# A change to a kernel

A Trainium2 kernel in raw Bass. Each change is traced through the code before it is run; then its result is given, and at the end why.

## The inputs

The reference program's inputs, by name, type and shape:

~~~text
x: float32 [128, 128, 128]
adj: float32 [128, 128, 128]
nodemask: float32 [128, 128]
L0_gnn_W1: float32 [5, 128, 256]
L0_gnn_b1: float32 [5, 256]
L0_gnn_W2: float32 [5, 256, 128]
L0_gnn_b2: float32 [5, 128]
L0_gnn_fusion_w: float32 [5]
L0_ffn_Wg: float32 [8, 128]
L0_ffn_bg: float32 [8]
L0_ffn_W1: float32 [8, 512, 128]
L0_ffn_b1: float32 [8, 512]
L0_ffn_W2: float32 [8, 128, 512]
L0_ffn_b2: float32 [8, 128]
L1_gnn_W: float32 [128, 128]
L1_gnn_b: float32 [128]
L1_ffn_sW1: float32 [128, 128]
L1_ffn_sb1: float32 [128]
L1_ffn_sW2: float32 [128, 128]
L1_ffn_sb2: float32 [128]
L1_ffn_sW3: float32 [128, 128]
L1_ffn_sb3: float32 [128]
L1_ffn_eW1: float32 [4, 128, 128]
L1_ffn_eb1: float32 [4, 128]
L1_ffn_eW2: float32 [4, 128, 64]
L1_ffn_eb2: float32 [4, 64]
L1_ffn_eW3: float32 [4, 64, 128]
L1_ffn_eb3: float32 [4, 128]
L1_ffn_gW: float32 [128, 4]
L1_ffn_gb: float32 [4]
~~~

## The kernel

This version passes the check below. Parts that the changes do not touch are left out, as marked.

~~~python
import numpy as np
import concourse.bass as bass
from concourse import mybir
from contextlib import ExitStack
F32 = mybir.dt.float32
F16 = mybir.dt.float16
F32R = mybir.dt.float32r
I32 = mybir.dt.int32
U16 = mybir.dt.uint16
ALU = mybir.AluOpType
ACT = mybir.ActivationFunctionType
AX = mybir.AxisListType
P = 128
B = 128
N = P
D = P
R = 4
# ... lines 18 to 28 left out
E0 = 8
# ... lines 30 to 32 left out
NT = (2 * B * N + E0 * (TILE - 1)) // TILE
NTP = NT
TB = 8
MB = B // TB
# ... lines 37 to 46 left out
def consts():
    i = np.arange(P)
    ident = np.eye(P, dtype=np.float32)
# ... lines 50 to 54 left out
    before = (i[:, None] < i[None, :]).astype(np.float32)
    b8 = (np.arange(E0)[None, :] < np.arange(E0)[:, None]).astype(np.float32)
    cf = np.concatenate([
# ... lines 58 to 60 left out
        np.broadcast_to(np.arange(P, dtype=np.float32), (P, P)),
        i[:, None].astype(np.float32),
        np.broadcast_to(np.arange(NTP, dtype=np.float32), (P, NTP)),
# ... lines 64 to 67 left out
    ], axis=1)
    ch = np.concatenate([
        before, np.ones((P, P), np.float32),
        np.broadcast_to(np.arange(P, dtype=np.float32), (P, P)),
        np.broadcast_to(np.arange(NCOL, dtype=np.float32), (P, NCOL)),
    ], axis=1).astype(np.float16)
# ... lines 74 to 79 left out
CF_C = CF_J + NTP
CF_Q = CF_C + B
CF_W = CF_Q + E0 + 2
CH_U, CH_1, CH_I, CH_H = 0, P, 2 * P, 3 * P
CH_W = 3 * P + NCOL
def build(nc, x_tok, x_grp, a_grp, w_grp, fus, wg, bg, w_exp, a_t, w_gcn, b_gcn, mask_t,
# ... lines 86 to 90 left out
    top = ExitStack()
    with top:
        def alloc(ctx, name, shape, dt=F32):
            return ctx.enter_context(nc.sbuf_tensor(name, shape, dt))
        def bank(ctx, name, shape, dt=F32):
            return ctx.enter_context(nc.psum_tensor(name, shape, dt))
        def sem(name):
            return top.enter_context(nc.semaphore(name))
# ... lines 99 to 123 left out
        xtok = alloc(top, "xtok", [P, B, D])
        cf = alloc(top, "cf", [P, CF_W])
        ch = alloc(top, "ch", [P, CH_W], F16)
        mhalf = alloc(top, "mhalf", [P, 2 * R])
        ident = cf[:, CF_ID:CF_ID + P]
        pos_i = alloc(top, "pos_i", [P, 2, B], I32)
        prob = alloc(top, "prob", [P, 2, B])
# ... lines 131 to 136 stand in the diff
        wall = alloc(top, "wall", [P, E0, EW])
        wgcn = alloc(top, "wgcn", [P, D])
        bgcn = alloc(top, "bgcn", [P, D])
        maskt = alloc(top, "maskt", [P, B])
        ws = alloc(top, "ws", [P, 3 * P])
        bs = alloc(top, "bs", [P, 2])
        w1 = alloc(top, "w1", [P, E1, P])
        w2 = alloc(top, "w2", [P, E1, P // 2])
        w3 = alloc(top, "w3", [P, 2, D])
        be = alloc(top, "be", [P, E1 + 2])
        vraw = alloc(top, "vraw", [KV, R, D])
        gws = alloc(top, "gws", [P, E1])
        gbs = alloc(top, "gbs", [P, E1])
        selraw = alloc(top, "selraw", [2 * R * E1, R, 2, P])
        lc_loaded = sem("l_consts_loaded")
        NC = 13
# ... lines 153 to 159 stand in the diff
        sel = alloc(early, "sel", [2 * GR, 2 * 32])
        wgt = alloc(early, "wgt", [P, E0])
        bgs = alloc(early, "bgs", [P, E0])
        an = [alloc(early, f"an{p}", [P, 2 * R, N]) for p in range(2)]
# ... lines 164 to 166 left out
        with ExitStack() as ctx:
            RG = 2 * R
            NB = B // RG
# ... lines 170 to 172 left out
            need = [max(min(t for t, (g, b) in enumerate(order)
                            if g == h and (b + 1) * R * GPT[g] >= min(B, RG * (i + 1)))
                        for h in range(len(GROUPS))) for i in range(NB)]
# ... lines 176 to 224 left out
            set_ = sem("g_set")
# ... lines 226 to 273 left out
            with nc.Block() as block:
                @block.sync
                def _(sp):
# ... lines 277 to 305 left out
                    sp.dma_start(cf[:, CF_ID:CF_ID + P], cf_d[:, CF_ID:CF_ID + P]).then_inc(id_loaded, 16)
                    sp.dma_start(fw[:, :], fus).then_inc(c_loaded, 16)
                    load(1)
                    sp.dma_start(cf[:, CF_ID + P:CF_W], cf_d[:, CF_ID + P:CF_W]).then_inc(rest_loaded, 16)
# ... lines 310 to 338 left out
                    for p in range(2):
                        sp.wait_ge(xln_stored[p], 8 * NB + 1)
# ... lines 341 to 343 left out
                def _(pool):
# ... lines 345 to 349 left out
                    def add(j):
# ... lines 351 to 384 left out
                    for k, m in ((1, 4), (2, 2)):
                        pool.wait_ge(deg_ready, NB + k)
                        nc.gpsimd.tensor_tensor(dsum[:, 0:m, :], dsum[:, 0:m, :], dsum[:, m:2 * m, :], ALU.add)\
                          .then_inc(deg_ready, 1)
                    pool.wait_ge(deg_ready, NB + 3)
                    nc.gpsimd.tensor_tensor(deg[:, :], dsum[:, 0, :], dsum[:, 1, :], ALU.add).then_inc(deg_ready, 1)
                    pool.wait_ge(deg_ready, NB + 4)
                @block.scalar
                def _(act):
                    for p in range(2):
                        act.sem_inc(rows_stored[p], 1)
                        act.sem_inc(xln_stored[p], 1)
# ... lines 397 to 440 left out
                def _(pe):
# ... lines 442 to 448 left out
                    pe.wait_ge(set_, 1)
# ... lines 450 to 522 left out
                def _(dve):
                    nc.vector.memset(ones[:, :], 1.0).then_inc(set_, 1)
                    dve.sem_inc(os_ready, 1)
                    def fusion():
# ... lines 527 to 529 left out
                        nc.vector.tensor_scalar(fe[:, :], fw[:, :], fm[:, 0:1], None, ALU.subtract).then_inc(fus_s, 1)
# ... lines 531 to 533 left out
                        nc.vector.reciprocal(fm[:, 2:3], fm[:, 1:2]).then_inc(fus_s, 1)
                        dve.wait_ge(fus_s, 4)
                        nc.vector.tensor_scalar(fw[:, :], fe[:, :], fm[:, 2:3], None, ALU.mult).then_inc(fus_s, 1)
# ... lines 537 to 542 left out
                    dve.sem_inc(lg_ready, 1)
# ... lines 544 to 549 left out
                    for t in TURNS:
# ... lines 551 to 559 left out
                        def step(ins):
                            ins.then_inc(tk, 1)
# ... lines 562 to 565 left out
                        if second:
                            if b % (NB // 2) == 0:
                                dve.wait_ge(x_loaded[b // (NB // 2)], 64)
# ... lines 569 to 591 left out
                        if middle:
                            dve.wait_ge(y_done, t)
                            nc.vector.tensor_tensor(ys[:, :, :], p_y[:, :, :],
                                                    dinv[(t - 1) % GA][:, :].unsqueeze(2).to_broadcast([P, R, D]),
                                                    ALU.mult).then_inc(ys_ready, 1)
# ... lines 597 to 614 left out
                        if middle:
# ... lines 616 to 620 left out
                            nc.vector.tensor_scalar(b2w[q][:, :], wj[q][:, GWID - D:GWID], wb[:, jw:jw + 1],
                                                    None, ALU.mult).then_inc(b2_s, 1)
                        if first:
# ... lines 624 to 631 left out
                            nc.vector.scalar_tensor_tensor(xsb[p][:, :], st[p][:, :, 1], -1.0, dsc[p][:, :],
                                                           ALU.mult, ALU.mult).then_inc(xsb_ready, 1)
                            dve.sem_inc(dinv_s, 1)
                        if back:
                            dve.wait_ge(z_done, t - 1)
                            nc.vector.tensor_tensor(zs[:, :, :], p_z[:, :, :],
                                                    dinv[(t - 2) % GA][:, :].unsqueeze(2).to_broadcast([P, R, D]),
                                                    ALU.mult).then_inc(zs_ready, 1)
# ... lines 640 to 658 left out
                        if back:
                            dve.wait_ge(o_done, t - 1)
                            dve.wait_ge(b2_s, t - 1)
                            for k in range(R):
                                last = nc.vector.scalar_tensor_tensor(os_[p][:, k, :], p_z[:, k, :],
                                                                      wdi[p][:, k:k + 1], b2w[p][:, :],
                                                                      ALU.mult, ALU.add)
                            last.then_inc(os_ready, 1)
                        if search:
                            after(8)
                            step(nc.vector.tensor_tensor(wd[:, :, :], wd[:, :, :], pri, ALU.mult))
                            nc.vector.tensor_tensor(dif[:, RG * c:RG * c + RG], tv[1][:, :], tv[0][:, :],
                                                    ALU.subtract)
                            after(9)
                            step(largest(tv[2], wd))
                        if logits:
                            dve.wait_ge(lg_done, c + 2)
                            dve.wait_ge(tk, TK * c + 8) if search else None
                            nc.vector.tensor_tensor(lt[:, :, :], p_lg.rearrange("p (b e) -> p b e", e=E0),
                                                    bgs[:, :].unsqueeze(1).to_broadcast([P, RG, E0]), ALU.add)\
                              .then_inc(lg_ready, 1)
                        if search:
                            after(10)
                            step(same(m1, wd, tv[2]))
                        if second:
                            dve.wait_ge(groot_done, b + 1)
                            nc.vector.scalar_tensor_tensor(gnb[u][:, :], gst[u][:, :, 1], -1.0, groot[u][:, :],
                                                           ALU.mult, ALU.mult).then_inc(gnb_ready, 1)
                        if search:
                            after(11)
                            step(nc.vector.tensor_tensor(mb[:, RG * c:RG * c + RG, :], m0, m1, ALU.add))
        early.close()
# ... lines 691 to 697 stand in the diff
            b8 = alloc(ctx, "b8", [P, E0, E0])
            base = alloc(ctx, "base", [P, E0])
            base4 = alloc(ctx, "base4", [P, E0], F16)
            end = alloc(ctx, "end", [P, E0])
            totx = alloc(ctx, "totx", [P, 2, 4 * E0], F16)
            bsel = alloc(ctx, "bsel", [P, E0])
            bq = alloc(ctx, "bq", [P, 1])
            win_i = alloc(ctx, "win_i", [P, MB], I32)
            neg_win = alloc(ctx, "neg_win", [P, MB])
            pos_f = alloc(ctx, "pos_f", [P, 2, B])
# ... lines 708 to 723 stand in the diff
            p_rows = [bank(ctx, f"p_rows{p}", [P, 512]) for p in range(2)]
            p_id = bank(ctx, "p_id", [P, 512])
            p_dis = bank(ctx, "p_dis", [P, 512])
            p_win = p_dis[:, 2 * P:2 * P + MB]
            s = sem("s_steps")
            exp_done = sem("s_exp_done")
            tot_done = sem("s_tot_done")
# ... lines 731 to 744 left out
            dis_turned = sem("s_dis_turned")
            deg_safe = sem("s_deg_safe")
            dis_done = sem("s_dis_done")
            with nc.Block() as block:
                @block.gpsimd
                def _(pool):
                    pool.wait_ge(deg_safe, 1)
                    nc.gpsimd.tensor_tensor(dis_g[:, :], deg[:, :], mhalf[:, 0:1].to_broadcast([P, N]), ALU.pow)\
                      .then_inc(dis_done, 1)
                    pool.wait_ge(dis_done, 1)
# ... lines 755 to 765 left out
                def _(act):
                    nc.scalar.activation(dif[:, :], dif[:, :], ACT.Exp).then_inc(exp_done, 1)
# ... lines 768 to 774 stand in the diff
                        nc.scalar.activation(gap[m % 2][:, :], ch[:, CH_H:CH_H + NCOL], ACT.Abs,
                                             bias=neg_win[:, m:m + 1]).then_inc(gap_ready, 1)
                    def hot(m):
                        act.wait_ge(gap_ready, m + 1)
                        last = nc.scalar.activation(oh[:, m, :], gap[m % 2][:, :], ACT.Relu, scale=-1.0, bias=1.0)
                        if m + 2 < MB:
# ... lines 781 to 788 left out
                    for m in range(MB):
# ... lines 790 to 794 left out
                        if m + AHEAD < MB:
                            hot(m + AHEAD)
                @block.tensor
                def _(pe):
# ... lines 799 to 803 left out
                    nc.tensor.matmul(p_cnt[:, 0:E0], ones16, totx[:, 0, 0:E0], start=True, stop=True)\
                      .then_inc(cnt_done, 1)
                    earlier = ch[:, CH_U:CH_U + P].rearrange("p (m t) -> p t m", t=TB)
                    for j in range(4):
                        for h in range(2):
                            last = nc.tensor.matmul(p_win[32 * j:32 * j + 32, :], totx[:, h, :], earlier[:, 2 * j + h, :],
                                                    start=(h == 0), stop=(h == 1))
                    last.then_inc(win_done, 1)
                    half = [slice(h * B // 2, (h + 1) * B // 2) for h in range(2)]
# ... lines 813 to 819 left out
                    for h in range(2):
                        nc.tensor.matmul(p_rank[h][:, :, :], ones16,
                                         base4[:, :].unsqueeze(1).to_broadcast([P, B // 2, E0]),
                                         start=False, stop=True).then_inc(rank_done, 1)
                    def place(m):
                        pe.wait_ge(rows_ready, m + 1)
                        nc.tensor.matmul(p_id[:, 0:NCOL], rows_[m % 2][:, :], oh[:, m, :],
# ... lines 827 to 846 stand in the diff
                    def step(ins):
                        count[0] += 1
                        ins.then_inc(s, 1)
# ... lines 850 to 857 stand in the diff
                            totx[:, h, 2 * E0 * h:2 * E0 * h + 2 * E0].rearrange("p (w e) -> p w e", e=E0),
                            p_tot[:, 0:E0].unsqueeze(1).to_broadcast([P, 2, E0]))
                    last.then_inc(tot_ready, 1)
                    nc.vector.tensor_tensor(tu[:, :, :], p_tot[:, 0:E0].unsqueeze(1).to_broadcast([P, B, E0]),
                                            ch[:, CH_U:CH_U + P].unsqueeze(2).to_broadcast([P, B, E0]), ALU.mult)\
                      .then_inc(tu_ready, 1)
                    dve.wait_ge(cnt_done, 1)
                    step(nc.vector.tensor_scalar(cnt_i[:, :], p_cnt[:, 0:E0], float(TILE - 1), None, ALU.add))
                    step(nc.vector.tensor_single_scalar(cnt_i[:, :], cnt_i[:, :], TILE.bit_length() - 1,
                                                        ALU.logical_shift_right))
                    step(nc.vector.tensor_copy(ntl[:, :], cnt_i[:, :]))
                    step(nc.vector.tensor_tensor(b8[:, :, :], ntl[:, :].unsqueeze(1).to_broadcast([P, E0, E0]),
                                                 cf[:, CF_B8:CF_B8 + E0 * E0].rearrange("p (a b) -> p a b", b=E0),
                                                 ALU.mult))
                    step(nc.vector.tensor_reduce(base[:, :], b8[:, :, :], AX.X, ALU.add))
                    nc.vector.tensor_scalar(base4[:, :], base[:, :], float(TILE // P), None, ALU.mult)\
                      .then_inc(base_ready, 1)
                    step(nc.vector.tensor_tensor(bsel[:, :], base[:, :], cf[:, CF_Q:CF_Q + E0], ALU.mult))
                    nc.vector.tensor_tensor(end[:, :], base[:, :], ntl[:, :], ALU.add)
                    step(nc.vector.tensor_reduce(bq[:, :], bsel[:, :], AX.X, ALU.add))
                    dve.wait_ge(win_done, 1)
                    step(nc.vector.tensor_scalar(win_i[:, :], p_win, bq[:, 0:1], cf[:, CF_Q + E0:CF_Q + E0 + 1],
                                                 ALU.add, ALU.add))
                    step(nc.vector.tensor_single_scalar(win_i[:, :], win_i[:, :], P.bit_length(),
# ... lines 882 to 888 stand in the diff
                            if k == 0:
                                dve.wait_ge(rank_done, h + 1)
                            last = nc.vector.tensor_tensor(wide[:, b, :], mask[k][:, b, :], p_rank[h][:, :, :], ALU.mult)
                        step(last)
                        step(nc.vector.tensor_reduce(pos_f[:, k, :], wide[:, :, :], AX.X, ALU.add))
                    step(nc.vector.tensor_copy(pos_i[:, :, :], pos_f[:, :, :]))
                    nc.vector.tensor_single_scalar(lo_i[:, :, :], pos_i[:, :, :], P - 1, ALU.bitwise_and)
                    step(nc.vector.tensor_scalar(par_i[:, :, :], pos_i[:, :, :], P.bit_length() - 1, 1,
                                                 ALU.logical_shift_right, ALU.bitwise_and))
# ... lines 898 to 924 stand in the diff
                            last = nc.vector.tensor_tensor(
                                lc[m % 2][:, k, :, :].rearrange("p t (a d) -> p t a d", d=2),
                                iota.unsqueeze(1).to_broadcast([P, TB, P // 2, 2]),
# ... lines 928 to 944 stand in the diff
                                                 ALU.add, ALU.max))
        lgp.close()
        with ExitStack() as ctx:
# ... lines 948 to 953 left out
            hr = [alloc(ctx, f"ehr{k}", [P, W]) for k in range(2)]
            hh = alloc(ctx, "ehh", [P, HC, W], F32R)
# ... lines 956 to 962 stand in the diff
            p_yo = bank(ctx, "p_eyo", [P, R, D])
            cols1 = lambda c: slice(c * P, (c + 1) * P)
            cols2 = lambda c: slice(H0 + c * D, H0 + (c + 1) * D)
# ... lines 966 to 972 stand in the diff
            h_done = sem("e_h_done")
            hr_ready = sem("e_hr_ready")
# ... lines 975 to 977 left out
            y_done = sem("e_y_done")
            yt_ready = sem("e_yt_ready")
# ... lines 980 to 985 stand in the diff
                    dst = y_d.rearrange("(t p) d -> p t d", p=P)
                    for j in range(NTP):
# ... lines 988 to 990 left out
                    for p in range(2):
                        sp.wait_ge(stored[p], 16 * ((NTP + 1 - p) // 2) + 1)
# ... lines 993 to 1005 stand in the diff
                    for j in range(2, NTP):
                        pool.wait_ge(x_done, j - 1)
# ... lines 1008 to 1098 left out
                def _(dve):
                    dve.sem_inc(stored[0], 1)
                    dve.sem_inc(stored[1], 1)
                    dve.sem_inc(hl_ready, 2)
                    def take(j, p, w, half, ready):
# ... lines 1104 to 1106 left out
                        nc.vector.tensor_tensor(wl[p][:, cols], w[:, cols], wh[p][:, cols].bitcast(F32),
                                                ALU.subtract).then_inc(ready, 1)
                    def of_tile(j):
                        e = dve.value_load(texp[0:1, bass.ds(j, 1)], min_val=0, max_val=E0 - 1)
                        return wall[:, bass.ds(e, 1), :].rearrange("p a w -> p (a w)")
# ... lines 1112 to 1114 left out
                    def x_lo(j, p):
                        dve.wait_ge(xh_ready, j + 1)
                        nc.vector.tensor_tensor(xl[p][:, :], p_x[:, :, :].rearrange("p r d -> p (r d)"),
                                                xh[p][:, :].bitcast(F32), ALU.subtract).then_inc(xl_ready, 1)
                    def h_lo(j, c):
                        dve.wait_ge(hh_ready, HC * j + c + 1)
                        nc.vector.tensor_tensor(hl[:, c, :], hr[c % 2][:, :], hh[:, c, :].bitcast(F32), ALU.subtract)\
                          .then_inc(hl_ready, 1)
                    def rows(j, p):
                        dve.wait_ge(y_done, j + 1)
                        nc.vector.tensor_scalar(yt[p][:, :], p_y[p][:, :], bc[p][:, HC:HC + 1], None,
                                                ALU.add).then_inc(yt_ready, 1)
                    def turn(i, p, after, before):
# ... lines 1128 to 1139 left out
                            x_lo(j + 1, q)
                        h_lo(j, 2)
# ... lines 1142 to 1151 stand in the diff
                    rows(NTP - 1, (NTP - 1) % 2)
        with ExitStack() as ctx:
            NB = B // R
# ... lines 1155 to 1157 left out
            cwd = alloc(ctx, "cwd", [2 * R * E1, R, P], F32R)
            wg1 = alloc(ctx, "wg1", [P, D])
# ... lines 1160 to 1166 stand in the diff
            rd = alloc(ctx, "rd", [P, R])
            nbm = alloc(ctx, "nbm", [P, R])
# ... lines 1169 to 1194 left out
            set_ = sem("l_set")
            v_s = sem("l_v_s")
            sum_done = sem("l_sum_done")
# ... lines 1198 to 1204 stand in the diff
            root_done = [sem(f"l_root_done{k}") for k in range(2)]
            nb_ready = [sem(f"l_nb_ready{k}") for k in range(2)]
# ... lines 1207 to 1223 left out
            exp_done = sem("l_exp_done")
# ... lines 1225 to 1236 left out
            with nc.Block() as block:
                @block.sync
                def _(sp):
                    def load(j, p):
                        sp.dma_start(at[p][:, :, :], a_t[:, bass.ds(R * j, R), :]).then_inc(a_loaded[p], 16)
                    def body(i, p, complete, norm, aggregate, hidden, finish):
# ... lines 1243 to 1247 left out
                        if finish:
                            sp.wait_ge(out_ready, j - 2)
                            sp.dma_start(out.rearrange("b n d -> n b d")[:, bass.ds(R * (j - 4), R), :],
                                         outx[p][:, :, :]).then_inc(stored[p], 16)
                    turns5(sp, NB, body)
                    for p in range(2):
                        sp.wait_ge(stored[p], 8 * NB + 1)
                @block.gpsimd
                def _(pool):
                    def rows(j, p, c, ks):
# ... lines 1258 to 1264 stand in the diff
                        nc.gpsimd.tensor_tensor(root[k][:, :], pre[k][:, :], mhalf[:, 0:R], ALU.pow)\
                          .then_inc(root_done[k], 1)
                    def body(i, p, complete, norm, aggregate, hidden, finish):
                        j = i + p
# ... lines 1269 to 1275 stand in the diff
                            rows(j + 1, q, 0, range(R))
                        if complete:
                            roots(j + 1, 0)
                        early = R // 2 if isinstance(j, int) and j <= 2 else R
                        if more:
                            rows(j + 1, q, 1, range(early))
                        if norm:
# ... lines 1283 to 1289 stand in the diff
                @block.scalar
                def _(act):
                    act.sem_inc(stored[0], 1)
                    act.sem_inc(stored[1], 1)
                    act.wait_ge(set_, 2)
# ... lines 1295 to 1297 left out
                    def normalise(b, k, scale):
                        act.wait_ge(nb_ready[k], b + 1)
                        act.sem_inc(passed, 1)
                        for r in range(R):
                            last = nc.scalar.activation(
                                xn[k][:, r, :], xtok[:, bass.ds(R * b + r, 1), :].rearrange("p a d -> p (a d)"),
                                ACT.Identity, scale=scale[:, r:r + 1], bias=nb[k][:, r:r + 1])
                        last.then_inc(xn_ready[k], 1)
                    def body(i, p, complete, norm, aggregate, hidden, finish):
# ... lines 1307 to 1322 left out
                        if aggregate:
                            act.wait_ge(hl_done, j - 1)
                            act.sem_inc(passed, 1)
# ... lines 1326 to 1335 left out
                        if hidden:
                            relu(c, 1, he[1][:, :], be[:, 1:2])
                            act.wait_ge(d_ready, 2 * j - 5)
                            nc.scalar.activation(sm[1][:, :, :], sm[1][:, :, :], ACT.Exp).then_inc(exp_done, 1)
                        if norm:
                            normalise(j - 1, 0, rd)
                        if hidden:
# ... lines 1343 to 1345 left out
                            nc.scalar.activation(sv[4][:, :], sv[4][:, :], ACT.Exp).then_inc(exp_done, 1)
# ... lines 1347 to 1352 left out
                def _(pe):
# ... lines 1354 to 1375 left out
                    def body(i, p, complete, norm, aggregate, hidden, finish):
# ... lines 1377 to 1410 left out
                        if finish:
                            pe.wait_ge(cw_ready, j - 3)
                            nc.tensor.transpose(p_ta[:, 0, :],
                                                cws[:, :, :, :].rearrange("p c r e -> p (c r e)").bitcast(F32),
                                                ident).then_inc(ct_done, 1)
# ... lines 1416 to 1445 left out
                    pe.wait_ge(set_, 5)
                    turns5(pe, NB, body)
                @block.vector
                def _(dve):
# ... lines 1450 to 1458 stand in the diff
                    nc.vector.tensor_copy(cwt[:, :], outx[1][0:KV, 0, :])
                    nc.vector.tensor_copy(cws[:, :, :, :].rearrange("p c r e -> p (c r e)"), outx[0][:, 0, :])\
                      .then_inc(set_, 1)
# ... lines 1462 to 1465 left out
                    nc.vector.tensor_tensor(dm[:, :], dis[:, :], maskt[:, :], ALU.mult)
                    nc.vector.tensor_copy(vout[:, :, :], vraw[:, :, :]).then_inc(v_s, 1)
                    dve.wait_ge(v_s, 2)
                    for a, b in ((32, 64), (96, 97)):
                        hi = vout[a:b, :, :].bitcast(F32)
                        nc.vector.tensor_tensor(vout[a:b, :, :], vraw[a:b, :, :], hi, ALU.subtract)\
                          .then_inc(set_, 1)
                    dve.wait_ge(sum_done, 1)
                    nc.vector.tensor_tensor(wg1[:, :], bgcn[:, :], p_out[:, 0, :], ALU.subtract).then_inc(v_s, 1)
                    dve.wait_ge(v_s, 3)
                    nc.vector.scalar_tensor_tensor(wg1[:, :], wg1[:, :], 1.0 / D, wgcn[:, :], ALU.mult, ALU.add)\
                      .then_inc(set_, 1)
# ... lines 1478 to 1480 left out
                    nc.vector.tensor_tensor(w1l[:, 0:E1, :], w1[:, :, :], w1h[:, 0:E1, :].bitcast(F32), ALU.subtract)
                    nc.vector.tensor_tensor(w1l[:, E1, :], ws[:, 0:P], w1h[:, E1, :].bitcast(F32), ALU.subtract)\
                      .then_inc(set_, 1)
                    pri = cf[:, CF_PRI + E0 - E1:CF_PRI + E0].unsqueeze(1).to_broadcast([P, R, E1])
                    over = lambda v: v[:, :].unsqueeze(2).to_broadcast([P, R, E1])
                    row = lambda b, r: xtok[:, bass.ds(R * b + r, 1), :].rearrange("p a d -> p (a d)")
# ... lines 1487 to 1492 left out
                    def body(i, p, complete, norm, aggregate, hidden, finish):
# ... lines 1494 to 1501 left out
                        def choice(k, r):
                            ins = nc.vector.scalar_tensor_tensor(row(j, r), yg[p][:, k, r, :],
# ... lines 1504 to 1515 left out
                        if norm:
# ... lines 1517 to 1521 left out
                            dve.sem_inc(passed, 1)
# ... lines 1523 to 1540 left out
                        if finish:
                            dve.wait_ge(ct_done, j - 3)
                            nc.vector.tensor_tensor(cwd[:, :, :],
# ... lines 1544 to 1546 left out
                                                    ALU.mult).then_inc(cwd_ready, 1)
                        if norm:
# ... lines 1549 to 1553 left out
                            nc.vector.scalar_tensor_tensor(nbm[:, :], st[0][:, :, 1], -1.0, rd[:, :],
                                                           ALU.mult, ALU.mult).then_inc(rd_s, 1)
                        if aggregate:
                            dve.wait_ge(gr_ready, j - 1)
                            dve.sem_inc(passed, 1)
                            batch = xtok[:, bass.ds(R * b, R), :]
                            nc.vector.tensor_tensor(batch, batch, gr[:, :, :], ALU.add).then_inc(x3_ready, 1)
# ... lines 1561 to 1564 left out
                        if aggregate:
                            dve.wait_ge(x3_ready, j - 1)
                            dve.sem_inc(passed, 1)
                            stats(b, 1)
                        if hidden:
                            dve.wait_ge(exp_done, 2 * j - 5)
# ... lines 1571 to 1610 left out
                        if aggregate:
                            dve.wait_ge(root_done[1], j - 1)
                            nc.vector.scalar_tensor_tensor(nb[1][:, :], st[1][:, :, 1], -1.0, root[1][:, :],
                                                           ALU.mult, ALU.mult).then_inc(nb_ready[1], 1)
                        if hidden:
# ... lines 1616 to 1619 left out
                            dve.wait_ge(exp_done, 2 * j - 4)
                            router(nc.vector.tensor_scalar(sv[5][:, :], sv[4][:, :], 1.0, None, ALU.add))
                            after(16)
                            nc.vector.reciprocal(sv[5][:, :], sv[5][:, :])
# ... lines 1624 to 1626 left out
                            nc.vector.tensor_tensor(sv[6][:, :], sv[4][:, :], sv[5][:, :], ALU.mult)\
# ... lines 1628 to 1631 left out
                            nc.vector.tensor_tensor(cw[:, :, :], sm[3][:, :, :], sm[5][:, :, :], ALU.add)\
                              .then_inc(cw_s, 1)
                        if finish:
                            dve.wait_ge(out_done, j - 3)
                            dve.wait_ge(stored[p], 8 * i - 31)
                            dve.sem_inc(passed, 1)
                            nc.vector.tensor_tensor(outx[p][:, :, :], xtok[:, bass.ds(R * (j - 4), R), :],
                                                    p_out[:, :, :], ALU.add).then_inc(out_ready, 1)
                        if hidden:
# ... lines 1641 to 1646 left out
                            nc.vector.tensor_tensor(cws[:, 1, :, :], cw[:, :, :], cws[:, 0, :, :].bitcast(F32),
                                                    ALU.subtract).then_inc(cw_ready, 1)
                        if complete:
                            dve.wait_ge(gathered[p], 64 * i + 128)
# ... lines 1651 to 1659 stand in the diff
                                choice(1, r)
                    turns5(dve, NB, body)
def layout(x, adj, nodemask, L0_gnn_W1, L0_gnn_b1, L0_gnn_W2, L0_gnn_b2, L0_gnn_fusion_w, L0_ffn_Wg, L0_ffn_bg,
# ... lines 1663 to 1671 left out
    for g, nodes in enumerate(GROUPS):
        n, per = GN[g], GPT[g]
        for b in range(GB[g]):
            for k in range(R):
                first = (b * R + k) * per
                for s, graph in enumerate(range(first, min(first + per, B))):
                    r = slice(s * n, (s + 1) * n)
                    x_grp[j, r, k, :] = x[graph][nodes]
                    a_grp[j, r, k, r] = adj[graph][np.ix_(nodes, nodes)].T
            w_grp[j] = np.concatenate([
                L0_gnn_W1[g], L0_gnn_W2[g].reshape(2, P, D).transpose(1, 0, 2).reshape(P, 2 * D),
                L0_gnn_b1[g].reshape(2, P).T, every(L0_gnn_b2[g])], axis=1)
# ... lines 1684 to 1689 left out
        np.zeros((P, E0, 1), f)], axis=2)
# ... lines 1691 to 1695 left out
    cf, ch, sel, selp = consts()
# ... lines 1697 to 1720 left out
~~~

## The check

Each version is built for the chip and then run in the instruction-level simulator with its race detector on. The run must end, and the outputs must be finite and agree with the reference within bounds. A version can fail by a data race, a semaphore race, a deadlock, NaN or inf, wrong values, a read of memory that it has not written, or a refusal by the build. The simulator fills memory that was never written with NaN and refuses most reads of bytes that still belong to an earlier tile.

## Change 1, to the kernel above

~~~diff
--- before.py
+++ after.py
@@ -131,6 +131,8 @@
         dis = alloc(top, "dis", [P, B])
         ids = alloc(top, "ids", [P, NCOL], I32)
         texp = alloc(top, "texp", [P, NTP], I32)
+        tex = alloc(top, "tex", [P, NTP])
+        dif = alloc(top, "dif", [P, B])
         x_loaded = [sem("x_loaded_first"), sem("x_loaded_second")]
         half_set = sem("half_set")
         passed = sem("passed")
@@ -153,7 +155,6 @@
         lgp = top.enter_context(ExitStack())
         mask = [alloc(lgp, f"mask{k}", [P, B, E0]) for k in range(2)]
         mb = alloc(lgp, "mb", [P, B, E0], F16)
-        dif = alloc(lgp, "dif", [P, B])
         dsum = alloc(lgp, "deg_sums", [P, 2 * R, N])
         deg = alloc(lgp, "deg", [P, N])
         early = top.enter_context(ExitStack())
@@ -691,7 +692,6 @@
         with ExitStack() as ctx:
             wide = alloc(ctx, "wide", [P, B, E0])
             dis_g = alloc(ctx, "dis_g", [P, N])
-            pm = alloc(ctx, "pm", [P, B])
             tu = alloc(ctx, "tu", [P, B, E0], F16)
             cnt_i = alloc(ctx, "cnt_i", [P, E0], I32)
             ntl = alloc(ctx, "ntl", [P, E0])
@@ -708,16 +708,14 @@
             lo_i = alloc(ctx, "lo_i", [P, 2, B], I32)
             par_i = alloc(ctx, "par_i", [P, 2, B], I32)
             lo2 = alloc(ctx, "lo2", [P, 2, B, 2], F16)
-            par = alloc(ctx, "par", [P, 2, B], F16)
-            val = alloc(ctx, "val", [P, 2, B, E0], F16)
-            mt = alloc(ctx, "mt", [P, 2, B // 2, 2, 4 * E0], F16)
+            part = [alloc(ctx, f"part{w}", [P, 2, B]) for w in range(2)]
+            mt = alloc(ctx, "mt", [P, 2, B // 2, 8 * E0], F16)
             lc = [alloc(ctx, f"lc{p}", [P, 2, TB, P], F16) for p in range(2)]
             rows_ = [alloc(ctx, f"window_rows{p}", [P, P], F16) for p in range(2)]
             gap = [alloc(ctx, f"gap{p}", [P, NCOL], F16) for p in range(2)]
             oh = alloc(ctx, "oh", [P, MB, NCOL], F16)
             idh = alloc(ctx, "idh", [P, NCOL], F16)
             tge = alloc(ctx, "tge", [P, NTP, E0])
-            tex = alloc(ctx, "tex", [P, NTP])
             p_rank = [bank(ctx, f"p_rank{h}", [P, B // 2, E0]) for h in range(2)]
             p_tot = bank(ctx, "p_tot", [P, 512])
             p_cnt = bank(ctx, "p_cnt", [P, 512])
@@ -768,7 +766,7 @@
                     zero = ch[:, CH_I:CH_I + 2 * E0].unsqueeze(1).to_broadcast([P, B // 2, 2 * E0])
                     for k in range(2):
                         for h in range(2):
-                            last = nc.scalar.activation(mt[:, k, :, h, 2 * E0 * (1 - h):2 * E0 * (1 - h) + 2 * E0],
+                            last = nc.scalar.activation(mt[:, k, :, 2 * E0 * (1 + h):2 * E0 * (1 + h) + 2 * E0],
                                                         zero, ACT.Copy, scale=0.0)
                     last.then_inc(pad_ready, 1)
                     def distance(m):
@@ -827,20 +825,21 @@
                                          start=(m == 0), stop=(m == MB - 1)).then_inc(id_done, 1)
                     pe.wait_ge(pad_ready, 1)
                     for m in range(MB):
+                        if m == MB - 1:
+                            pe.wait_ge(dis_done, 1)
+                            nc.tensor.transpose(p_dis[:, 0:N], dis_g[:, :], ident).then_inc(dis_turned, 1)
                         pe.wait_ge(hot_ready, m + 1)
                         for j in range(4):
                             for h in range(2):
                                 for k in range(2):
                                     last = nc.tensor.matmul(p_rows[m % 2][32 * j:32 * j + 32, 0:P],
-                                                            mt[:, k, m * TB // 2 + j, h, :],
+                                                            mt[:, k, m * TB // 2 + j, 4 * E0 * h:4 * E0 * h + 4 * E0],
                                                             lc[m % 2][:, k, 2 * j + h, :],
                                                             start=(h == 0 and k == 0), stop=(h == 1 and k == 1))
                         last.then_inc(rows_done, 1)
                         if m >= 1:
                             place(m - 1)
                     place(MB - 1)
-                    pe.wait_ge(dis_done, 1)
-                    nc.tensor.transpose(p_dis[:, 0:N], dis_g[:, :], ident).then_inc(dis_turned, 1)
                 @block.vector
                 def _(dve):
                     count = [0]
@@ -850,8 +849,6 @@
                         dve.wait_ge(s, count[0])
                     nc.vector.memset(totx[:, :, :], 0.0)
                     nc.vector.tensor_scalar(deg[:, :], deg[:, :], 1.0, 1e-8, ALU.add, ALU.add).then_inc(deg_safe, 1)
-                    code = cf[:, CF_C:CF_C + B].unsqueeze(2).to_broadcast([P, B, E0])
-                    step(nc.vector.tensor_tensor(val[:, 0, :, :], mask[0][:, :, :], code, ALU.mult))
                     dve.wait_ge(tot_done, 1)
                     for h in range(2):
                         last = nc.vector.tensor_copy(
@@ -882,7 +879,6 @@
                                                         ALU.logical_shift_right))
                     nc.vector.tensor_scalar(neg_win[:, :], win_i[:, :], -2.0, cf[:, CF_Q + E0 + 1:CF_Q + E0 + 2],
                                             ALU.mult, ALU.add).then_inc(win_ready, 1)
-                    nc.vector.tensor_tensor(val[:, 1, :, :], mask[1][:, :, :], code, ALU.mult)
                     for k in range(2):
                         for h in range(2):
                             b = slice(h * B // 2, (h + 1) * B // 2)
@@ -898,27 +894,19 @@
                     nc.vector.tensor_copy(lo2[:, :, :, :].rearrange("p k b d -> p (k b) d"),
                                           lo_i[:, :, :].rearrange("p k b -> p (k b)").unsqueeze(2)
                                           .to_broadcast([P, 2 * B, 2]))
-                    step(nc.vector.tensor_copy(par[:, :, :], par_i[:, :, :]))
-                    def part(k, c, w):
-                        a = slice(c * B // 4, (c + 1) * B // 4)
-                        return [mt[:, k, a, h, 2 * E0 * h + E0 * w:2 * E0 * h + E0 * w + E0] for h in range(2)]
-                    def half_(x, k, c, h):
-                        return x[:, k, c * B // 2:(c + 1) * B // 2].rearrange("p (i h) -> p h i", h=2)[:, h, :]
+                    code = cf[:, CF_C:CF_C + B].unsqueeze(1).to_broadcast([P, 2, B])
+                    step(nc.vector.tensor_tensor(part[1][:, :, :], par_i[:, :, :], code, ALU.mult))
+                    step(nc.vector.tensor_tensor(part[0][:, :, :], code, part[1][:, :, :], ALU.subtract))
+                    used = mt[:, :, :, :].rearrange("p k i (q c) -> p k i q c", c=2 * E0)
+                    for w in range(2):
+                        for k in range(2):
+                            nc.vector.tensor_tensor(
+                                used[:, k, :, 0:4:3, E0 * w:E0 * w + E0],
+                                mask[k][:, :, :].rearrange("p (i h) e -> p i h e", h=2),
+                                part[w][:, k, :].rearrange("p (i h) -> p i h", h=2).unsqueeze(3)
+                                .to_broadcast([P, B // 2, 2, E0]), ALU.mult)
                     iota = ch[:, CH_I:CH_I + P].rearrange("p (a d) -> p a d", d=2)
                     for m in range(MB):
-                        if m % (MB // 2) == 0:
-                            c = m // (MB // 2)
-                            v = val[:, :, c * B // 2:(c + 1) * B // 2, :].rearrange("p k (i h) e -> p k h i e", h=2)
-                            for k in range(2):
-                                for h in range(2):
-                                    last = nc.vector.tensor_tensor(
-                                        part(k, c, 1)[h], v[:, k, h, :, :],
-                                        half_(par, k, c, h).unsqueeze(2).to_broadcast([P, B // 4, E0]), ALU.mult)
-                            step(last)
-                            for k in range(2):
-                                for h in range(2):
-                                    nc.vector.tensor_tensor(part(k, c, 0)[h], v[:, k, h, :, :], part(k, c, 1)[h],
-                                                            ALU.subtract)
                         if m >= 2:
                             dve.wait_ge(rows_done, m - 1)
                         for k in range(2):
@@ -928,17 +916,12 @@
                                 lo2[:, k, TB * m:TB * m + TB, :].unsqueeze(2).to_broadcast([P, TB, P // 2, 2]),
                                 ALU.is_equal)
                         last.then_inc(hot_ready, 1)
+                    dve.wait_ge(dis_turned, 1)
+                    nc.vector.tensor_copy(dis[:, :], p_dis[:, 0:N])
                     step(nc.vector.tensor_tensor(tge[:, :, :],
                                                  cf[:, CF_J:CF_J + NTP].unsqueeze(2).to_broadcast([P, NTP, E0]),
                                                  end[:, :].unsqueeze(1).to_broadcast([P, NTP, E0]), ALU.is_ge))
                     step(nc.vector.tensor_reduce(tex[:, :], tge[:, :, :], AX.X, ALU.add))
-                    step(nc.vector.tensor_scalar(texp[:, :], tex[:, :], float(E0 - 1), None, ALU.min))
-                    dve.wait_ge(exp_done, 1)
-                    step(nc.vector.tensor_scalar(pm[:, :], dif[:, :], 1.0, None, ALU.add))
-                    step(nc.vector.reciprocal(prob[:, 0, :], pm[:, :]))
-                    step(nc.vector.tensor_tensor(prob[:, 1, :], dif[:, :], prob[:, 0, :], ALU.mult))
-                    dve.wait_ge(dis_turned, 1)
-                    nc.vector.tensor_copy(dis[:, :], p_dis[:, 0:N])
                     dve.wait_ge(id_done, MB)
                     step(nc.vector.tensor_copy(idh[:, :], p_id[:, 0:NCOL]))
                     step(nc.vector.tensor_scalar(ids[:, :], idh[:, :].bitcast(U16), float(-CODE), 0.0,
@@ -956,7 +939,6 @@
             hl = alloc(ctx, "ehl", [P, HC, W], F32R)
             yt = [alloc(ctx, f"eyt{p}", [P, W]) for p in range(2)]
             yo = [alloc(ctx, f"eyo{p}", [P, R, D]) for p in range(2)]
-            idx = [alloc(ctx, f"eidx{p}", [P, R], I32) for p in range(2)]
             p_x = bank(ctx, "p_ex", [P, R, D])
             p_h = [bank(ctx, f"p_eh{c}", [P, W]) for c in range(HC)]
             p_y = [bank(ctx, f"p_ey{p}", [P, W]) for p in range(2)]
@@ -966,7 +948,6 @@
             w1_ready = sem("e_w1_ready")
             w2_ready = sem("e_w2_ready")
             gathered = pair("e_gathered")
-            idx_ready = sem("e_idx_ready")
             x_done = sem("e_x_done")
             xh_ready = sem("e_xh_ready")
             xl_ready = sem("e_xl_ready")
@@ -980,6 +961,7 @@
             yo_done = sem("e_yo_done")
             yo_ready = sem("e_yo_ready")
             stored = pair("e_stored")
+            set_ = sem("e_set")
             with nc.Block() as block:
                 @block.sync
                 def _(sp):
@@ -993,13 +975,10 @@
                 @block.gpsimd
                 def _(pool):
                     def gather(j, p):
-                        nc.gpsimd.tensor_copy(idx[p][:, :], ids[:, bass.ds(j * R, R)]).then_inc(idx_ready, 1)
-                        pool.wait_ge(idx_ready, j + 1)
-                        pool.sem_inc(passed, 1)
                         for k in range(R):
                             pool.indirect_dma_start(
                                 out=xg[p][:, k, :], out_offset=None, in_=xln_d,
-                                in_offset=bass.IndirectOffsetOnAxis(ap=idx[p][:, k:k + 1], axis=0))\
+                                in_offset=bass.IndirectOffsetOnAxis(ap=ids[:, R * j + k:R * j + k + 1], axis=0))\
                                 .then_inc(gathered[p], 16)
                     gather(0, 0)
                     gather(1, 1)
@@ -1142,10 +1121,17 @@
                         if after and before:
                             take(j + 1, q, w, 1, w2_ready)
                         h_lo(j, 3)
+                    nc.vector.tensor_scalar(texp[:, :], tex[:, :], float(E0 - 1), None, ALU.min).then_inc(set_, 1)
+                    dve.wait_ge(set_, 1)
                     for t in range(2):
                         w = of_tile(t)
                         take_1(t, t, w)
                         take(t, t, w, 1, w2_ready)
+                    nc.vector.tensor_scalar(prob[:, 1, :], dif[:, :], 1.0, None, ALU.add).then_inc(set_, 1)
+                    dve.wait_ge(set_, 2)
+                    nc.vector.reciprocal(prob[:, 0, :], prob[:, 1, :]).then_inc(set_, 1)
+                    dve.wait_ge(set_, 3)
+                    nc.vector.tensor_tensor(prob[:, 1, :], dif[:, :], prob[:, 0, :], ALU.mult)
                     x_lo(0, 0)
                     for j in range(NTP):
                         turn(j - j % 2, j % 2, j < NTP - 1, j >= 1)
@@ -1160,7 +1146,6 @@
             dm = alloc(ctx, "dm", [P, B])
             at = [alloc(ctx, f"at{p}", [P, R, P]) for p in range(2)]
             yg = [alloc(ctx, f"yg{p}", [P, 2, R, D]) for p in range(2)]
-            idx = [alloc(ctx, f"idx{p}", [P, 2, R], I32) for p in range(2)]
             st = [alloc(ctx, f"st_l{k}", [P, R, 3]) for k in range(2)]
             pre = [alloc(ctx, f"pre_l{k}", [P, R]) for k in range(2)]
             root = [alloc(ctx, f"root_l{k}", [P, R]) for k in range(2)]
@@ -1198,7 +1183,6 @@
             cw_s = sem("l_cw_s")
             a_loaded = pair("l_a_loaded")
             gathered = pair("l_gathered")
-            idx_ready = sem("l_idx_ready")
             a_ready = sem("l_a_ready")
             x2_ready = sem("l_x2_ready")
             pre_ready = [sem(f"l_pre_ready{k}") for k in range(2)]
@@ -1258,7 +1242,7 @@
                         for k in ks:
                             pool.indirect_dma_start(
                                 out=yg[p][:, c, k, :], out_offset=None, in_=y_d,
-                                in_offset=bass.IndirectOffsetOnAxis(ap=idx[p][:, c, k:k + 1], axis=0))\
+                                in_offset=bass.IndirectOffsetOnAxis(ap=pos_i[:, c, R * j + k:R * j + k + 1], axis=0))\
                                 .then_inc(gathered[p], 16)
                     def roots(n, k):
                         pool.wait_ge(pre_ready[k], n)
@@ -1269,7 +1253,6 @@
                         q = 1 - p
                         more = complete and not (isinstance(j, int) and j == NB - 1)
                         if more:
-                            pool.wait_ge(idx_ready, j + 2)
                             if norm:
                                 pool.wait_ge(x2_ready, 2 * j)
                             pool.sem_inc(passed, 1)
@@ -1283,7 +1266,6 @@
                             roots(j, 1)
                         if more:
                             rows(j + 1, q, 1, range(early, R))
-                    pool.wait_ge(idx_ready, 1)
                     rows(0, 0, 0, range(R))
                     rows(0, 0, 1, range(R))
                     turns5(pool, NB, body)
@@ -1450,9 +1432,6 @@
                     dve.sem_inc(h_ready, 2)
                     dve.sem_inc(out_ready, 1)
                     dve.sem_inc(rc_ready, 1)
-                    for p in range(2):
-                        last = nc.vector.tensor_copy(idx[p][:, :, :], pos_i[:, :, R * p:R * p + R])
-                        last.then_inc(idx_ready, 1)
                     nc.vector.memset(outx[1][:, 0, :], 1.0)
                     nc.vector.memset(outx[0][:, 0, :], 0.0).then_inc(v_s, 1)
                     dve.wait_ge(v_s, 1)
@@ -1651,9 +1630,6 @@
                             dve.sem_inc(passed, 1)
                             for r in range(R):
                                 choice(0, r)
-                            if not (isinstance(j, int) and j >= NB - 2):
-                                nc.vector.tensor_copy(idx[p][:, :, :], pos_i[:, :, bass.ds(R * (j + 2), R)])\
-                                  .then_inc(idx_ready, 1)
                             dve.wait_ge(x2_ready, 2 * j + 1)
                             dve.sem_inc(passed, 1)
                             for r in range(R):
~~~

### Trace

1. The diff, in order.
- `tex` [P,NTP] and `dif` [P,B] become top allocations; `dif` leaves `lgp`.
- The `s` phase loses `pm`, `par`, `val` and its own `tex`. It gains `part[0..1]` [P,2,B] F32, and `mt` becomes [P,2,B//2,8*E0].
- ScalarE pad slices of `mt` are rewritten.
- TensorE: matmul slices of `mt` change, and the `p_dis` transpose moves into trip m = MB-1.
- VectorE: `val` products go; `part` and four products into `used` come. The `dis` copy moves up; `texp` and `prob` work leaves.
- Expert phase: `idx` and `idx_ready` go, gathers read `ids`, `set_` is added, and `texp` and `prob` are computed here.
- Last phase: `idx` and `idx_ready` go, and gathers read `pos_i`.

2. `mt` layout. E0 = 8, so one row is 64 halves. Old slot h=0 held data in 0..15 and pad in 16..31. Old slot h=1 held pad in 32..47 and data in 48..63. The new pad `2 * E0 * (1 + h)` gives 16..31 and 32..47. `used` splits into q = 0..3 of 16; `0:4:3` picks q = 0 and 3, i.e. 0..15 and 48..63, with `E0 * w` inside. Matmul slices `4 * E0 * h` give 0..31 and 32..63. Every column has one writer, at the old flat address.

3. Product shapes. The output is [P,64,2,8] with steps 64, 48, 1: three free dims. `mask[k]` gives [P,64,2,8] and `part[w][:, k, :]` gives [P,64,2] broadcast over 8. Three 3-D patterns are what the Trainium skill's Vector scalar-operands page names for the tensor-tensor layout. Image b = 2i+h lands in row i, slot h, as the matmul's `m * TB // 2 + j` with `2 * j + h` expects: m=0 uses rows 0..3, m=7 rows 28..31, m=15 rows 60..63.

4. Values. Old: val = mask·code, w=1 part val·par, w=0 part the difference. New: part[1] = par·code, part[0] = code − part[1], then times a 0/1 mask. These agree. `par_i` is I32 beside F32 `code`; the Trainium skill's VectorE page has integer operands converted, exact below 2^24, and `par_i` is 0 or 1. F16 rounding occurs at the `mt` write, where `val` rounded the same code before.

5. Ordering of these products. `par_i` is produced by a `step`, which increments `s` and waits on it. `part[1]` is stepped before `part[0]` reads it, and `part[0]` is stepped before the products. `lo2` has no increment of its own, but `part[1]`'s step stands between it and the first `lc` compare. The `mt` products precede the m=0 compare whose `last.then_inc(hot_ready, 1)` TensorE awaits; VectorE is a strict FIFO. Pads are covered by `pe.wait_ge(pad_ready, 1)`.

6. Could the moved transpose meet p_win in bank `p_dis`? Its `first_mm` clears bits for the whole bank. At m=15 TensorE has passed `hot_ready` 15 from trip 14, and VectorE issues that long after the stepped read of `p_win` into `win_i`. The p_win groups ended at `win_done`. Nothing accumulates there again. `p_id` is another bank: two p_rank, p_tot, p_cnt, two p_rows, p_id and p_dis make eight.

7. Can it deadlock? TensorE waits `dis_done` 1; Pool's pow needs only `deg_safe`, raised by VectorE's second instruction. VectorE waits `dis_turned` only after its sixteenth `hot_ready` increment. `rows_done` 14 at VectorE's m=15 comes from TensorE's trip 13, before the transpose. No cycle. The `dis` copy reads the bank after its last writer.

8. `tex`, `texp`. `tex` ends in a step of the `s` block and now outlives it as a top tensor. In the expert block VectorE writes `texp`, raises `set_` to 1 and waits for it before the first `value_load`. Does another engine load `texp`? The only printed reader is `of_tile` in the VectorE body; most other bodies are left out, so nothing printed shows one.

9. `dif` and `prob`. `dif` is no longer freed by `lgp.close()`. Its Exp is ScalarE's first instruction in the previous block, and that block ends before this one starts. `wait_ge(exp_done, 1)` is thus replaced by the block boundary, and ScalarE's FIFO places the gap and hot-mask work after Exp. Sequence: prob[1] = dif+1, `set_` 2 waited; prob[0] = its reciprocal, `set_` 3 waited; prob[1] = dif·prob[0]. The overwritten operand has been read by then. The last product has no increment, but many waited VectorE instructions follow it before the last phase.

10. Expert gathers. TILE follows from R·P = 512 rows: NTP = (32768+8·511)//512 = 71, last column 4·70+3 = 283. `ids` is closed by its step in the preceding block and is never rewritten. Removing the copy also removes the Pool-to-DMA hazard. Buffer reuse of `xg` stays with `pool.wait_ge(x_done, j - 1)`. Here j is a Python integer.

11. Last phase: did `idx_ready` guard `yg` as well? Gather j+1 overwrites `yg[1-p]`, read by choices of j-1. The old wait j+2 was raised after choice(0) only, so choice(1) already depended on `pool.wait_ge(x2_ready, 2 * j)`. Two increments per turn (`2 * j + 1` is awaited between them) make 2j the end of turn j-1. At j=0 gather 1 fills untouched `yg[1]` with no guard needed. At j=1 the wait is 2, provided `norm` is on; `normalise(j - 1, ...)` puts it one turn behind `complete`, so on from j=1. At j=15 it is 30, at j=30 it is 60. Coverage holds.

12. `pos_i` is written only in the `s` block by a step, so gathers 0 and 1 may start at once. Highest column 4·31+3 = 127, in range.

13. Is j an integer there? `pos_i[:, c, R * j + k:R * j + k + 1]` is a plain slice, while neighbours use `bass.ds` and `isinstance(j, int)`. `turns5` is left out. The expert phase used `bass.ds(j * R, R)` with an integer j too, so that idiom proves nothing. This stays an open risk of a build refusal, not a finding.

14. Space. Longer-lived `tex` (284 bytes) and `dif` (512) add little, and the `s` phase drops more than it adds. The total cannot be formed.

15. Weighing. No printed line shows a fault. The riskiest new access is the early gather into `yg`, closed by `pool.wait_ge(x2_ready, 2 * j)`; next is `texp`, closed by `dve.wait_ge(set_, 1)`. What remains is the dynamic-slice question in `turns5` and unseen `texp` readers. The forecast is a pass.

Verdict before the run: it passes the check (chance of passing: 77 in 100).

### Result

The version failed with a data race.

~~~text
RaceCondition: Single-core race (core 0)
WRITE(totx) without proper synchronization with prior op WRITE(totx) which is DVE instruction #636, but this WRITE is only synchronized with DVE instructions through #635.
Prior Instruction I-3718 : DVE Memset out=[dt.uint32@totx_set:[[32, 128], [1, 32]]] mode=Const constant=0 
Current Instruction I-3721 : DVE TensorCopy wait:S[s_tot_done]>=1 out=[dt.float16@totx_set:[[64, 128], [1, 16]]] in=[dt.float32@p_tot_set:[[512, 128], [0, 2], [1, 8]]] 
~~~

## Trying a fix

The message names both writers of `totx` on DVE. The prior one, instruction #636, is Memset I-3718; the current one is TensorCopy I-3721, whose only printed wait is `s_tot_done` >= 1, and which is synchronized with DVE only through #635, just short of the memset. The memset `nc.vector.memset(totx[:, :, :], 0.0)` has no increment, and the `deg` update behind it raises `deg_safe`, on which VectorE never waits. In the kernel before the change, the `val[:, 0]` product came next inside `step`, and waiting for its increment also covered the memset. The change deleted that product together with the wait. `tot_done` reports TensorE's work, not the memset. A repair can make VectorE wait for the memset's completion before the copies. Putting the memset inside `step` ties the wait to the write itself. Elsewhere in the printed code the removed steps leave a later step or other wait, or a block boundary, between dependent VectorE accesses.

~~~diff
--- before.py
+++ after.py
@@ -848,5 +848,5 @@
                         ins.then_inc(s, 1)
                         dve.wait_ge(s, count[0])
-                    nc.vector.memset(totx[:, :, :], 0.0)
+                    step(nc.vector.memset(totx[:, :, :], 0.0))
                     nc.vector.tensor_scalar(deg[:, :], deg[:, :], 1.0, 1e-8, ALU.add, ALU.add).then_inc(deg_safe, 1)
                     dve.wait_ge(tot_done, 1)
~~~

The memset increments `s` and VectorE waits for it before the `deg` update and both copies into `totx`, so the two writes are ordered. The count in `step` advances by itself, and the wait depends on nothing but the memset, so no deadlock arises. No space is added. The build was evidently completed, which removes the dynamic-slice doubt. What remains is a second race hidden behind this one, likely only at a left-out reader of `texp` or in the early gathers. Chance of passing: 85 in 100.

The patched version passed the check.

The run confirms the cause and shows no second fault; the patched version was not run on a chip. The patch cures the fault. VectorE now waits before the `deg` update that raises `deg_safe` for Pool, where the old wait stood behind it. The code also offers `dve.wait_ge(deg_safe, 1)` before the copies, untried. All of the change is kept.

## Why change 1 failed

The rule that decides the case is the message's: a second VectorE write to the bytes of an earlier VectorE write needs a wait, an explicit drain or a block boundary that covers the first. Until the change, a later instruction's increment and wait gave that cover, since VectorE completes in order.

The Trainium skill's VectorE page says the DRAIN is no data-visibility fence. It measured stale reads, not two writes, and one intervening op removed them; here the `deg` op intervenes. Harm on a chip is thus not settled.

The trace in hindsight. No step checked which waits cover the instructions at the head of the VectorE body. Step 1 recorded "`val` products go", and from step 3 on the trace compared the values and examined the order only of what replaced them. It was tacitly assumed that the value computed was all that the deleted line supplied.

Step 7 came closest: it used `deg_safe` as "raised by VectorE's second instruction" but did not look at the first instruction, the fill. The printed lines show that after the deletion the next own-engine wait on `s` comes only after the `totx` copies. What TensorE waits for before `tot_done` is left out; the message shows that no cover for the memset comes from there.

Step 15's "No printed line shows a fault" was therefore false. Steps 9 and 11 did follow removed waits, `exp_done` and `idx_ready`, but the list stopped short of this one. Step 13's doubt about dynamic slices did not turn into a build refusal, and the patched version passed with those slices and the early gathers in place.

To carry over. When a change deletes an instruction that also increments and waits on a semaphore, list the earlier instructions on that engine that the wait covered, also those whose own increment the engine does not wait for, and check that a wait still covers each before the bytes that it wrote are written or read again.
